# A change to a kernel

A Trainium2 kernel in raw Bass. Each change is traced through the code before it is run; then its result is given, and at the end why.

## The inputs

The reference program's inputs, by name, type and shape:

~~~text
x: float32 [1354, 128]
adj: float32 [1354, 1354]
L0_gnn_W: float32 [128, 128]
L0_gnn_B: float32 [128]
L0_ffn_Wg: float32 [128, 8]
L0_ffn_bg: float32 [8]
L0_ffn_bias: float32 [8]
L0_ffn_W1: float32 [8, 128, 256]
L0_ffn_b1: float32 [8, 256]
L0_ffn_W2: float32 [8, 256, 128]
L0_ffn_b2: float32 [8, 128]
L1_gnn_gat_W: float32 [3, 128, 128]
L1_gnn_gat_a: float32 [3, 256, 1]
L1_gnn_edge_Wih: float32 [384, 128]
L1_gnn_edge_Whh: float32 [384, 128]
L1_gnn_edge_bih: float32 [384]
L1_gnn_edge_bhh: float32 [384]
L1_gnn_node_Wih: float32 [384, 128]
L1_gnn_node_Whh: float32 [384, 128]
L1_gnn_node_bih: float32 [384]
L1_gnn_node_bhh: float32 [384]
L1_ffn_router_w: float32 [8, 128]
L1_ffn_w1: float32 [8, 341, 128]
L1_ffn_w2: float32 [8, 128, 341]
L1_ffn_w3: float32 [8, 341, 128]
~~~

## The kernel

This version passes the check below. Parts that the changes do not touch are left out, as marked.

~~~python
from contextlib import ExitStack
import concourse.bass as bass
from concourse import mybir
F32 = mybir.dt.float32
F32R = mybir.dt.float32r
BF16 = mybir.dt.bfloat16
I32 = mybir.dt.int32
ALU = mybir.AluOpType
ACT = mybir.ActivationFunctionType
AX = mybir.AxisListType
P = 128
N = 1354
T = -(-N // P)
NP = T * P
CW = 512
C = -(-N // CW)
E = 8
H0 = 256
M0 = H0 // P
H1 = 341
HIDDEN = E * H1
def hidden_tiles():
    out = []
    for first, last in ((0, 3), (3, 6), (6, 8)):
        out += [(a, min(P, last * H1 - a)) for a in range(first * H1, last * H1, P)]
    return out
HT = hidden_tiles()
M1 = len(HT)
HT_EXPERTS = [(a // H1, (a + r - 1) // H1) for a, r in HT]
HT_MIXED = [m for m in range(M1) if HT_EXPERTS[m][0] != HT_EXPERTS[m][1]]
HT_NEW = [m == 0 or HT_EXPERTS[m] != HT_EXPERTS[m - 1] for m in range(M1)]
HT_SET = [sum(HT_NEW[:m + 1]) - 1 for m in range(M1)]
SETS1 = HT_SET[-1] + 1
SET_END = [max(m for m in range(M1) if HT_SET[m] == i) + 1 for i in range(SETS1)]
K = 3
SIGN = -(1 << 31)
PARTS = 3
BUCKET = 104.0
BUCKETS = 40
BELOW = 832.0
ABOVE = 16.0
ROUND = 12582912.0
HUGE = 1.0e38
NO_EDGE = -9.0e15
def rows(t):
    return min(P, N - t * P)
def width(c):
    return min(CW, N - c * CW)
def cols(c):
    return slice(c * CW, c * CW + width(c))
# ... lines 51 to 57 stand in the diff
RINGM = 4
RING1 = 5
W2_PARTS = [(0, 4, P), (4, 7, P), (7, 8, HT[7][1]), (8, 12, P), (12, 15, P), (15, 16, HT[15][1]), (16, 20, P), (20, 21, P),
            (21, 22, HT[21][1])]
STAGE = 2 * H1
UNITS_C = -(-T // 2)
UNITS = C * UNITS_C
RINGY = 7
RINGT = 2
def unit(g):
# ... lines 68 to 101 stand in the diff
LN_AT = {key: n for n, key in enumerate(LN_ORDER)}
MAIN_PE = {
    (0, 0): [("spread", 3)], (0, 1): [("spread", 4)], (0, 2): [("spread", 5)], (0, 3): [("turned", 1)], (0, 4): [("spread", 6), ("gates", 0, 1)],
    (0, 5): [("spread", 7)], (0, 6): [("spread", 8)], (0, 7): [("turned", 2)], (0, 9): [("mid", 0, 1)], (1, 7): [("gates", 0, 2)],
    (1, 10): [("mid", 0, 2)], (2, 1): [("turned", 3)], (2, 9): [("turned", 4)], (2, 10): [("turned", 5), ("gates", 1, 0)], (3, 3): [("mid", 1, 0)],
    (3, 10): [("turned", 6)], (4, 0): [("turned", 7)], (4, 4): [("turned", 8), ("mean", 3, 0)], (4, 7): [("var", 3, 0)], (4, 10): [("logits", 3)],
    (6, 4): [("gates", 1, 1)], (6, 6): [("turn", 3), ("mid", 1, 1)], (7, 4): [("mean", 3, 1)], (7, 8): [("var", 3, 1)], (8, 5): [("logits", 4)]}
MAIN_DVE = {
    (0, 0): [("blend", 0, 0)], (0, 4): [("add", 0, 0)], (1, 0): [("mid", 0, 1)], (1, 4): [("blend", 0, 1)], (1, 6): [("add", 0, 1)],
    (1, 7): [("top", 1)], (2, 0): [("share", 1)], (2, 1): [("rest", 1, 0)], (2, 2): [("rest", 1, 1)], (2, 4): [("mid", 0, 2)],
    (2, 6): [("blend", 0, 2)], (2, 7): [("add", 0, 2)], (2, 10): [("top", 2)], (3, 3): [("share", 2)], (3, 4): [("rest", 2, 0)],
    (3, 8): [("mid", 1, 0)], (3, 10): [("rest", 2, 1)], (4, 1): [("blend", 1, 0)], (4, 4): [("add", 1, 0)], (4, 8): [("center", 3, 0)],
    (5, 0): [("scale", 3, 0)], (5, 7): [("scores", 3)], (6, 4): [("shares", 3), ("ranks", 3)], (6, 6): [("weights", 3)], (6, 7): [("turn", 3)],
    (6, 9): [("mid", 1, 1)], (7, 2): [("blend", 1, 1)], (7, 4): [("add", 1, 1)], (7, 6): [("center", 3, 1)], (8, 5): [("scale", 3, 1)],
    (8, 7): [("scores", 4)], (8, 10): [("shares", 4)]}
MAIN_ACT = [
    ("spread", 3), ("spread", 4), ("spread", 5), ("turned", 1), ("spread", 6), ("spread", 7), ("gates", 0, 1), ("spread", 8), ("new", 0, 1),
    ("turned", 2), ("gates", 0, 2), ("factor", 1), ("part", 1, 0), ("part", 1, 1), ("part", 1, 2), ("turned", 3), ("new", 0, 2), ("turned", 4),
    ("factor", 2), ("support", 0), ("gates", 1, 0), ("part", 2, 0), ("turned", 5), ("part", 2, 1), ("new", 1, 0), ("part", 2, 2), ("table",),
    ("turned", 6), ("turned", 7), ("turned", 8), ("center", 3, 0), ("var", 3, 0), ("rank", 3), ("support", 1), ("table", "tanh"), ("gates", 1, 1),
    ("new", 1, 1), ("center", 3, 1), ("table",), ("var", 3, 1), ("rank", 4)]
PE1 = {0: [("gates", 1, 2)], 1: [("mid", 1, 2)], 9: [("turn", C + 1)], 12: [("mean", 3, 2)], 16: [("var", 3, 2)],
       28: [("logits", C + 2)], 36: [("turn", C + 2)]}
ACT1 = {0: [("gates", 1, 2)], 1: [("new", 1, 2)], 14: [("center", 3, 2)], 17: [("table",), ("var", 3, 2)],
        30: [("table",), ("rank", C + 2)]}
DVE1 = {0: [("mid", 1, 2)], 1: [("blend", 1, 2)], 2: [("add", 1, 2)], 5: [("ranks", C + 1)], 7: [("weights", C + 1)],
        9: [("turn", C + 1)], 13: [("center", 3, 2)], 18: [("scale", 3, 2)], 29: [("scores", C + 2)], 31: [("shares", C + 2)],
        32: [("ranks", C + 2)], 34: [("weights", C + 2)], 37: [("turn", C + 2)]}
GBUF = 5
SPLIT_AFTER = 4 * T + 5
THREE = 6
def build(nc, xT_d, adjT_d, W_d, B_d, Wg_d, bg_d, bias_d, W1_d, b1_d, W2_d, b2_d,
          gW_d, gWT_d, ga_d, eWih_d, eWhh_d, ebih_d, ebhh_d, nWih_d, nWhh_d, nbih_d, nbhh_d,
          rw_d, w1_d, w3_d, w2_d, out_d, rows_d):
    with ExitStack() as ctx:
        def sb(name, shape, dt=F32):
            return ctx.enter_context(nc.sbuf_tensor(name, shape, dt))
        def sem(name):
            return ctx.enter_context(nc.semaphore(name))
        def place(slot, bytes_, variants):
            out = []
            for variant in variants:
                used = 0
                with ExitStack() as inner:
                    for name, shape, dt in variant:
                        tensor = inner.enter_context(nc.sbuf_tensor(name, shape, dt))
                        if not name.startswith("pad"):
                            out.append(tensor)
                        n = 2 if dt == BF16 else 4
                        for d in shape[1:]:
                            n *= d
                        used += n
                assert used <= bytes_, (slot, used, bytes_)
            sb(slot, [P, bytes_ // 4])
            return out
        xT = sb("xT", [P, N])
        zT = sb("zT", [P, NP])
        gruw = sb("gruw", [P, 2, 3 * P])
        (regL, regLr) = place("slotL", 6 * CW * 4, [
            [("regL", [P, 6 * CW], F32)],
            [("regLr", [P, 6 * CW], F32R)],
        ])
        regR = sb("regR", [P, 1030])
        ident = sb("ident", [P, P])
        sel6 = sb("sel6", [P, 6])
        sel16f = sb("sel16f", [P, E])
        sel16 = sb("sel16", [P, E], F32R)
        tri = sb("tri", [P, E, E])
        one = sb("one", [P, 1])
        zero = sb("zero", [P, 1])
        meanw = sb("meanw", [P, 1])
        eps = sb("eps", [P, 1])
        above = sb("above", [P, 1])
        tiny = sb("tiny", [P, 1])
        rowW = sb("rowW", [1, P])
        cmat = sb("cmat", [P, P])
        gate_bias = sb("gate_bias", [P, 2, E])
        rstd = sb("rstd", [P, 3, T])
        gru_b = sb("gru_b", [P, 2, 2, 3])
        gru_c = sb("gru_c", [P, 2, 4])
        b1c = sb("b1c", [P, E * M0])
# ... lines 183 to 206 left out
        (W1hi, W1lo, W2s, hr_ring, GT0, Wl0, Wg, wcat, gWT, b2x, b2hi, b2lo, nsT, ge, pr_ring, stage, z3hi, z3lo, prr_ring) = place("slotC", 46144, [
            [("W1hi", [P, E, H0], F32R), ("W1lo", [P, E, H0], F32R), ("W2s", [P, E, M0, P], F32),
             ("hr_ring", [P, RING0, CW], F32), ("GT0", [P, 2, CW], F32R), ("Wl0", [P, P], F32), ("Wg", [P, E], F32),
# ... lines 210 to 242 left out
        rank = regR[:, 0:2 * 4 * E * E].rearrange("p (i n) -> p i n", i=2)
# ... lines 244 to 296 left out
        bk = [ctx.enter_context(nc.psum_tensor(f"bank{i}", [P, CW], F32)) for i in range(8)]
        B_SIDE = bk[0]
        B_GNN, B_Y0 = bk[2], bk[3]
        B_GATE = [bk[4], bk[1]]
# ... lines 301 to 319 left out
        def unit_rows(g):
            _, a, _ = unit(g)
            return rows(a)
        def unit_adj(g):
            c, a, k = unit(g)
            return adjT[0:rows(a), a:a + k, cols(c)]
        def unit_y(g):
            c, a, k = unit(g)
            return y_units[0:rows(a), g % RINGY, 0:k, 0:width(c)]
        def unit_t(g):
            c, a, k = unit(g)
            return t_units[0:rows(a), g % RINGT, 0:k, 0:width(c)]
        names = """x_in adjT_in0 adjT_in1 adjT_in2 adjT_first0 adjT_first1 adjT_first2 wts0_in gate_in W1_in ffn0_in gat_in gru_in node_in
# ... lines 333 to 338 left out
            logits_ps logits_read route_d route_e route_step gates_set gt_ps gt_set
            gate_ps h_ps h_relu h_gated y_mm v_ps v_set htok_ps htok_set hw_ps hw_set u18_set
# ... lines 341 to 345 left out
            w13_hi w13_lo w2_hi w2_split h1_ps h3_ps s_silu s_gated m_set m_hi m_lo y1_mm rows_out gate_in4""".split()
        s = {n: sem(n) for n in names}
        def at(eng, name, value):
            if value > 0:
                eng.wait_ge(s[name], value)
# ... lines 351 to 359 left out
        def _(sp):
# ... lines 361 to 378 left out
            sp.dma_start(gate_bias[:, 0, :], bg_d.to_broadcast([P, E])).then_inc(s["gate_in"], 16)
            sp.dma_start(gate_bias[:, 1, :], bias_d.to_broadcast([P, E])).then_inc(s["gate_in"], 16)
# ... lines 381 to 414 left out
            def gate_rows(c):
                w = width(c)
                sp.wait_ge(s["gt_set"], C + c + 1)
                sp.dma_start(rows_d[c * E:(c + 1) * E, 0:w], GT1[0:E, cols(c)]).then_inc(s["rows_out"], 16)
                sp.wait_ge(s["rows_out"], 16 * (c + 1))
            def gate_load(n):
# ... lines 421 to 427 left out
                for e, a, b in gate_loads(n):
                    sp.dma_start(gate_buf(n)[a:b, :, :], halves(rows_d[c * E + e:c * E + e + 1, 0:w].to_broadcast([b - a, w]), w)
# ... lines 430 to 445 left out
        def _(pool):
# ... lines 447 to 479 left out
            pool.tensor_copy(GT0[:, :, :].rearrange("p i n -> p (i n)"), zero[:, 0:1].to_broadcast([P, 2 * CW])).then_inc(s["pad_zero"], 1)
# ... lines 481 to 515 left out
        def _(act):
# ... lines 517 to 522 left out
            def ln_rsqrt(l, c):
# ... lines 524 to 528 left out
                nc.scalar.activation(y, v, ACT.Exp, scale=-0.5).then_inc(s["ln_y0"], 1)
                at(act, "ln_y0", n + 1)
                nc.scalar.activation(v, y, ACT.Square).then_inc(s["ln_y2"], 1)
            def rec_square(g):
                c, a, _ = unit(g)
# ... lines 534 to 544 left out
            def rec_first(g):
                act.wait_ge(s["rec_log"], g + 1)
                nc.scalar.activation(unit_y(g), unit_y(g), ACT.Exp, scale=-0.5).then_inc(s["rec_set"], 1)
# ... lines 548 to 550 left out
            def sensitivity(g):
                at(act, "sens_arg", g + 1)
                nc.scalar.activation(unit_y(g), unit_y(g), ACT.Exp, scale=-2.0).then_inc(s["sens_exp"], 1)
# ... lines 554 to 564 left out
            def negative_part(t):
# ... lines 566 to 568 left out
                nc.scalar.activation(junk[0:r, t % 2, :], adjT[0:r, t, :], ACT.Relu, scale=-1.0,
# ... lines 570 to 574 left out
            def side(task):
                kind = task[0]
                if kind == "sq":
                    rec_square(task[1])
                elif kind == "ln":
                    rec_log(task[1])
                elif kind == "inv":
                    rec_first(task[1])
                elif kind == "arg":
                    argument(task[1])
                elif kind == "exp":
                    sensitivity(task[1])
                elif kind == "center":
                    ln_square(*task[1:])
                elif kind == "var":
                    ln_rsqrt(*task[1:])
                elif kind == "rank":
# ... lines 592 to 594 left out
                elif kind == "neg":
                    negative_part(task[1])
                elif kind == "htok":
                    h_tokens(task[1])
                elif kind == "hw":
# ... lines 600 to 606 left out
            def rows_y0():
                act.wait_ge(s["rows_act"], 1)
                nc.scalar.activation(rstd[:, 1, :], rstd[:, 0, :], ACT.Exp, scale=-0.5).then_inc(s["rows_act"], 1)
# ... lines 610 to 670 left out
            for q in range(TILES0):
                c, e, m = q // (E * M0), q // M0 % E, q % M0
# ... lines 673 to 675 left out
                nc.scalar.activation(hr_ring[:, q % RING0, 0:w], B_H[q % 3][:, 0:w], ACT.Relu,
                                     bias=b1c[:, e * M0 + m:e * M0 + m + 1]).then_inc(s["h_relu"], 1)
                for task in ACT0.get(q, []):
                    side(task)
            side(("center", 2, C - 1))
            side(("var", 2, C - 1))
            side(("htok", C - 1))
            for t in tiles(C - 1):
                side(("hw", t))
            act.preload_act_table_set("exp_and_others")
            at(act, "nr_set", 1)
            nc.scalar.activation(regR[:, 712:745], bq[:, 2, :], ACT.Exp, scale=-1.0).then_inc(s["g_set"], 1)
# ... lines 688 to 690 left out
            def gates(n, c):
# ... lines 692 to 697 left out
                nc.scalar.activation(tr[:, 0:w], b_r[:, 0:w], ACT.Tanh, scale=0.5, bias=gru_c[:, n, 0:1]).then_inc(s["gru_t"], 1)
                nc.scalar.activation(tz[:, 0:w], b_z[:, 0:w], ACT.Tanh, scale=0.5, bias=gru_c[:, n, 1:2]).then_inc(s["gru_t"], 1)
# ... lines 700 to 721 left out
            def bucket_factor(c):
# ... lines 723 to 725 left out
                nc.scalar.activation(d, d, ACT.Exp, scale=BUCKET, bias=above[:, 0:1]).then_inc(s["x_exp"], 1)
            def spread_copy(i):
# ... lines 728 to 734 left out
                nc.scalar.activation(spread[:, k, cols(c)], bank, ACT.Relu, scale=-1.0, bias=one[0:PARTS * BUCKETS, 0:1]).then_inc(s["spread_set"], 1)
# ... lines 736 to 784 left out
            with act.If(general == 1):
# ... lines 786 to 788 left out
                for c in range(C):
# ... lines 790 to 793 left out
                    if c < 2:
# ... lines 795 to 797 left out
                        for task in [("center", 3, c), ("table",), ("var", 3, c), ("rank", C + c)]:
# ... lines 799 to 801 left out
        def _(pe):
# ... lines 803 to 811 left out
            def ln_mean(l, c):
# ... lines 813 to 815 left out
                nc.tensor.matmul(ln_bank(l, c)[:, 0:w], meanw[:, 0:1].to_broadcast([P, P]), xT[:, cols(c)],
                                 start=True, stop=True).then_inc(s["ln_mean"], 1)
            def ln_var(l, c):
# ... lines 819 to 821 left out
                nc.tensor.matmul(ln_bank(l, c)[:, 0:w], meanw[:, 0:1].to_broadcast([P, P]), ln_buffers(l, c)[1],
                                 start=True, stop=True).then_inc(s["ln_var"], 1)
            def sums(g):
                c, a, k = unit(g)
# ... lines 826 to 837 left out
            def logits(n):
# ... lines 839 to 845 left out
            def turn(n):
                l, c = divmod(n, C)
                at(pe, "gates_set", n + 1)
                take_side("gt_set", n + 1)
                for i, t in enumerate(tiles(c)):
                    mm = nc.tensor.transpose(B_SIDE[0:16, i * P:(i + 1) * P], g16[:, i, :].bitcast(F32), ident[:, :])
                mm.then_inc(s["gt_ps"], 1)
            def h_tokens(c):
                at(pe, "ln_z", LN_AT[2, c] + 1)
                take_side("htok_set", c + 1)
                for i, t in enumerate(tiles(c)):
                    mm = nc.tensor.transpose(B_SIDE[:, i * P:(i + 1) * P], zT[:, t * P:(t + 1) * P], ident[:, :])
                mm.then_inc(s["htok_ps"], 1)
            def score_weights():
                pe.wait_ge(s["gat_in"], 48)
                take_side("v_set", 1)
                for k in range(K):
                    mm = nc.tensor.matmul(B_SIDE[:, 2 * k:2 * k + 2], gWT[:, k, :], ga[:, 2 * k:2 * k + 2], start=True, stop=True)
                mm.then_inc(s["v_ps"], 1)
            def head_products(t):
                take_side("hw_set", 2 * (t + 1))
                nc.tensor.matmul(B_SIDE[:, 0:K * P + 6], zT[:, t * P:(t + 1) * P], wcat[:, :],
                                 start=True, stop=True).then_inc(s["hw_ps"], 1)
            def side(task):
                kind = task[0]
                if kind == "unit":
                    sums(task[1])
                elif kind == "mean":
                    ln_mean(*task[1:])
                elif kind == "var":
                    ln_var(*task[1:])
                elif kind == "logits":
                    logits(task[1])
                elif kind == "turn":
                    turn(task[1])
                elif kind == "htok":
                    h_tokens(task[1])
                elif kind == "hw":
                    head_products(task[1])
                elif kind == "v":
                    score_weights()
            pe.wait_ge(s["const_set"], CONSTS)
            pe.wait_ge(s["zpad_set"], 3)
            pe.wait_ge(s["x_in"], 16)
            for c in range(C):
                nc.tensor.matmul(B_CENTER[c][:, 0:width(c)], cmat[:, :], xT[:, cols(c)], start=True, stop=True).then_inc(s["center_ps"], 1)
            pe.wait_ge(s["wts0_in"], 32)
            nc.tensor.matmul(B_SIDE[:, 0:P], cmat[:, :], Wl0[:, :], start=True, stop=True)
            nc.tensor.matmul(B_SIDE[:, P:2 * P], one[0:1, 0:1].to_broadcast([1, P]), rowW[0:1, 0:P], start=True, stop=True).then_inc(s["wc0_ps"], 1)
            def messages(c):
                for i, t in enumerate(tiles(c)):
                    mm = nc.tensor.matmul(B_MSG[c][0:rows(t), i * P:(i + 1) * P], xT[:, t * P:t * P + rows(t)], Wc[:, :], start=True, stop=True)
                mm.then_inc(s["msg_ps"], 1)
            for c in range(C):
                pe.wait_ge(s["square_set"], c + 1)
                for t in tiles(c):
                    mm = nc.tensor.matmul(B_ROWS[:, t:t + 1], squares[:, t * P:(t + 1) * P], meanw[:, 0:1], start=True, stop=True)
            mm.then_inc(s["rows_ps"], 1)
            pe.wait_ge(s["wc0_set"], 2)
            messages(0)
            messages(1)
            messages(2)
            sums(0)
            sums(1)
            for g in range(2, UNITS_C):
                sums(g)
            side(("mean", 1, 0))
            side(("var", 1, 0))
            pe.wait_ge(s["ffn0_in"], 80)
            side(("logits", 0))
            at(pe, "W1_lo", 2)
            at(pe, "b2_split", 2)
            at(pe, "sel16_set", 1)
            def down(q):
                c, e, m = q // (E * M0), q // M0 % E, q % M0
                w = width(c)
                if e == 0 and m == 0:
                    at(pe, "x2_ready", c)
                    nc.tensor.matmul(B_Y0[:, 0:w], b2hi[:, :], GT0[:, c % 2, 0:w], start=True, stop=False)
                    nc.tensor.matmul(B_Y0[:, 0:w], b2lo[:, :], GT0[:, c % 2, 0:w], start=False, stop=False)
# ... lines 926 to 931 stand in the diff
                if e == 0 and m == 0:
                    at(pe, "z_split", c + 1)
                    if q == 0:
                        at(pe, "msg_set", C)
                at(pe, "h_relu", q - 2)
                exact(B_H[q % 3][:, 0:w], (W1hi[:, e, m * P:(m + 1) * P], W1lo[:, e, m * P:(m + 1) * P]),
# ... lines 938 to 948 stand in the diff
                down(q)
            def neighbours(j):
                r = rows(j)
                at(pe, "offdiag_set", j + 1)
                at(pe, "htok_set", j // 4 + 1)
                for c in range(C):
                    ns = nc.tensor.matmul(B_NS[c][:, 0:width(c)], hTok[0:r, j, :], adjT[0:r, j, cols(c)],
                                          start=(j == 0), stop=(j == T - 1))
                    if j == T - 1:
                        ns.then_inc(s["ns_mm"], 1)
            def scores(j):
                r = rows(j)
                if j == 0:
                    at(pe, "x2_ready", C)
                at(pe, "u18_set", 2 * (j // 4 + 1))
                at(pe, "mask_set", j + 1)
                for c in range(C):
                    mm = nc.tensor.matmul(B_E18[c][0:18, 0:width(c)], u18[0:r, j, 0, :], masks[0:r, j, cols(c)],
                                          start=(j == 0), stop=(j == T - 1))
                if j == T - 1:
                    mm.then_inc(s["e18_mm"], 1)
            side(("mean", 2, C - 1))
            for j in range(8):
                scores(j)
            side(("var", 2, C - 1))
            neighbours(0)
            side(("htok", C - 1))
            for i, t in enumerate(tiles(C - 1)):
                side(("hw", t))
                neighbours(1 + i)
            for j in range(8, T):
                scores(j)
            at(pe, "neg_max", 1)
            take_side("flag_set", 1)
            nc.tensor.matmul(B_SIDE[0:1, 0:1], negtot[:, 0:1], one[:, 0:1], start=True, stop=True).then_inc(s["neg_ps"], 1)
            neighbours(4)
            neighbours(5)
            at(pe, "flag_set", 1)
            any_negative = pe.value_load(flag[0:1, 0:1], min_val=0, max_val=1)
            at(pe, "e18_set", C)
            with pe.If(any_negative == 1):
                for j in range(T):
                    r = rows(j)
                    at(pe, "nmask_set", j + 1)
                    for c in range(C):
                        mm = nc.tensor.matmul(B_E18[c][0:18, 0:width(c)], u18[0:r, j, 1, :], masks[0:r, j, cols(c)],
                                              start=(j == 0), stop=(j == T - 1))
                mm.then_inc(s["nmask_used"], 1)
                at(pe, "ne18_set", C)
            for t in range(T):
                r = rows(t)
                mm = nc.tensor.matmul(B_COL[0:r, t * 6:(t + 1) * 6], e18[:, t * P:t * P + r], sel6[0:18, :], start=True, stop=True)
            mm.then_inc(s["col_ps"], 1)
            for j in range(6, T):
                neighbours(j)
            at(pe, "gen_max", 1)
            take_side("flag_set", 2)
            nc.tensor.matmul(B_SIDE[0:1, 0:1], gen[:, 0:1], one[:, 0:1], start=True, stop=True).then_inc(s["gen_ps"], 1)
            def new_product(n, c):
                w = width(c)
                nc.tensor.matmul(GRU_BANK[n][c][3][:, 0:w], gruw[:, 1, 2 * P:3 * P], zT[:, cols(c)], start=True, stop=True
                                 ).then_inc(s["gru_nh"], 1)
            def diagonal(n, c):
                for i, t in enumerate(tiles(c)):
                    r = rows(t)
                    mm = nc.tensor.matmul(GRU_BANK[n][c][4][:, i * P:i * P + r], dcol[0:r, t:t + 1].to_broadcast([r, P]),
                                          ident[0:r, 0:r], start=True, stop=True)
                mm.then_inc(s["diag_ps"], 1)
            def gates(n, c):
                w = width(c)
                src = ES[c][:, 0:w] if n else nsT[:, cols(c)]
                b_r, b_z, b_ni, _, _ = GRU_BANK[n][c]
                if n == 0:
                    at(pe, "gru_in", 96)
                    at(pe, "col_set", 1)
                    at(pe, "ns_set", C)
                    at(pe, "x_edge", c)
                else:
                    at(pe, "node_in", 32)
                    at(pe, "es_set", c + 1)
# ... lines 1029 to 1039 left out
            def gat_side(task):
# ... lines 1041 to 1048 left out
                else:
                    if task == ("logits", C):
# ... lines 1051 to 1062 left out
            def spread_onehot(i):
# ... lines 1064 to 1069 left out
                for n, t in enumerate(tiles(c)):
                    r = rows(t)
                    source = bins[0:r, t * K + k:t * K + k + 1].to_broadcast([r, PARTS * BUCKETS])
# ... lines 1073 to 1105 left out
            def slow_top(h):
# ... lines 1107 to 1113 left out
                for a in range(0, w, P):
                    n = min(P, w - a)
                    mm = nc.tensor.matmul(B_RDEN[:, a:a + n], one[0:n, 0:1].to_broadcast([n, P]), pr_ring[0:n, 3, a:a + n],
                                          start=True, stop=True)
                mm.then_inc(s["slow_m"], 1)
            def slow_total(h):
                at(pe, "slow_den", h + 1)
                nc.tensor.matmul(B_MROW[:, 0:width(h // K)], one[:, 0:1].to_broadcast([P, P]), pr_ring[:, 4, 0:width(h // K)],
# ... lines 1122 to 1183 left out
            with pe.If(general == 1):
# ... lines 1185 to 1187 left out
                for c in range(C):
# ... lines 1189 to 1193 left out
                    if c < 2:
                        gates(1, c)
                        mid(1, c)
                        for task in [("mean", 3, c), ("var", 3, c), ("logits", C + c), ("turn", C + c)][:4 - c]:
# ... lines 1198 to 1201 left out
        def _(dve):
# ... lines 1203 to 1207 left out
            def ln_scale(l, c):
# ... lines 1209 to 1218 left out
                if l in (1, 3):
                    hi, lo = (zhi[:, c % 2, 0:w], zlo[:, c % 2, 0:w]) if l == 1 else (z3hi[:, cols(c)], z3lo[:, cols(c)])
                    k = c + (C if l == 3 else 0)
                    if l == 1:
                        at(dve, "h_ps", (c - 1) * E * M0)
# ... lines 1224 to 1249 left out
            step = [0]
            def link(ins):
                step[0] += 1
                ins.then_inc(s["route_step"], 1)
                dve.wait_ge(s["route_step"], step[0])
            def x1(c):
# ... lines 1256 to 1262 left out
            def route_scores(n):
# ... lines 1264 to 1266 left out
                if l == 0:
                    at(dve, "bgs_set", 1)
                    nc.vector.tensor_tensor(L, read, gate_bias[:, 0, :].unsqueeze(1).to_broadcast([P, k, E]), ALU.add).then_inc(s["logits_read"], 1)
# ... lines 1270 to 1274 left out
                nc.vector.tensor_tensor(D, L, m1.unsqueeze(2).to_broadcast([P, k, E]), ALU.subtract).then_inc(s["route_d"], 1)
            def route_shares(n):
                l, k, L, D, X, G, m1, m2 = route_views(n)
                if l:
# ... lines 1279 to 1281 left out
                    link(nc.vector.tensor_tensor(L, X, m2.unsqueeze(2).to_broadcast([P, k, E]), ALU.mult))
            def route_ranks(n):
                l, k, L, D, X, G, m1, m2 = route_views(n)
                g4 = [rank[:, i, 0:k * E * E].rearrange("p (t e f) -> p t e f", t=k, e=E) for i in range(2)]
                other = L.unsqueeze(2).to_broadcast([P, k, E, E])
                own = L.unsqueeze(3).to_broadcast([P, k, E, E])
                link(nc.vector.tensor_tensor(g4[0], other, own, ALU.is_gt))
                link(nc.vector.tensor_tensor(g4[1], other, own, ALU.is_ge))
                link(nc.vector.tensor_tensor(g4[1], g4[1], tri[:, :, :].unsqueeze(1).to_broadcast([P, k, E, E]), ALU.mult))
                link(nc.vector.tensor_tensor(g4[0], g4[0], g4[1], ALU.max))
                link(nc.vector.tensor_reduce(G, g4[0], AX.X, ALU.add))
            def route_gates(n):
# ... lines 1294 to 1303 left out
                if l:
                    at(dve, "gt_ps", n)
                    nc.vector.tensor_tensor(g16[:, 0:k, 0:E].bitcast(F32), G, m2.unsqueeze(2).to_broadcast([P, k, E]), ALU.mult
                                            ).then_inc(s["gates_set"], 1)
                    return
                link(nc.vector.tensor_tensor(G, G, m2.unsqueeze(2).to_broadcast([P, k, E]), ALU.mult))
# ... lines 1310 to 1317 left out
            def turned(n):
# ... lines 1319 to 1322 left out
                if l == 0:
                    at(dve, "pad_zero", 2)
                    at(dve, "gate_ps", (c - 1) * E)
                    nc.vector.tensor_copy(GT0[0:16, c % 2, 0:w], B_SIDE[0:16, 0:w]).then_inc(s["gt_set"], 1)
                else:
                    nc.vector.tensor_copy(GT1[0:E, cols(c)], B_SIDE[0:E, 0:w]).then_inc(s["gt_set"], 1)
# ... lines 1329 to 1340 left out
            def row_diagonal(t):
                r = rows(t)
                at(dve, "dcol_set", t)
                nc.vector.tensor_tensor_reduce(rank[0:r, 0, 0:r], adjT[0:r, t, t * P:t * P + r], ident[0:r, 0:r], 1.0, 0.0,
# ... lines 1345 to 1351 left out
            def x2(c):
                at(dve, "y_mm", (c + 1) * E * M0)
                nc.vector.tensor_tensor(xT[:, cols(c)], xT[:, cols(c)], B_Y0[:, 0:width(c)], ALU.add).then_inc(s["x2_ready"], 1)
            def side(task):
                kind = task[0]
                if kind == "x2":
                    x2(task[1])
                elif kind == "sign":
# ... lines 1360 to 1362 left out
                elif kind == "step":
                    newton_step(task[1])
                elif kind == "cut":
                    cutoff(task[1])
                elif kind == "x1":
                    x1(task[1])
                elif kind == "center":
                    ln_center(*task[1:])
                elif kind == "scale":
                    ln_scale(*task[1:])
                elif kind == "rank":
                    route(task[1])
                elif kind == "turn":
                    turned(task[1])
                elif kind == "split":
                    split_u(task[1])
                elif kind == "mask":
                    positive(task[1])
                elif kind == "diag":
# ... lines 1382 to 1404 left out
            nc.vector.tensor_copy(sel16[:, :], sel16f[:, :]).then_inc(s["sel16_set"], 1)
# ... lines 1406 to 1442 left out
            x1(0)
# ... lines 1444 to 1456 left out
            for q in range(TILES0):
                c, e, m = q // (E * M0), q // M0 % E, q % M0
                w = width(c)
                at(dve, "gate_ps", q // M0 + 1)
                at(dve, "h_relu", q + 1)
                hr = hr_ring[:, q % RING0, 0:w]
                nc.vector.tensor_tensor(hr, hr, B_GATE[q // M0 % 2][:, 0:w], ALU.mult).then_inc(s["h_gated"], 1)
                for task in DVE0.get(q, []):
                    side(task)
            x2(C - 1)
            side(("center", 2, C - 1))
# ... lines 1468 to 1472 left out
            side(("scale", 2, C - 1))
# ... lines 1474 to 1578 left out
            def bucket_weights():
                oh = onehot.rearrange("p (n b) -> p n b", b=BUCKETS)
                number = bucket_no[:, :].unsqueeze(1).to_broadcast([P, T * K, BUCKETS])
                link(nc.vector.tensor_tensor(oh, number, bq[:, 1, :].unsqueeze(2).to_broadcast([P, T * K, BUCKETS]), ALU.is_equal))
                for i in range(PARTS):
                    g4 = gpart[:, i, :].rearrange("p (t k) -> p t k", t=T).unsqueeze(3).to_broadcast([P, T, K, BUCKETS])
# ... lines 1585 to 1601 left out
            def bucket_top(c):
                a, b, n, shape, sums, x, d, top = group(c)
                number = bucket_no[:, :].unsqueeze(1).to_broadcast(shape)
# ... lines 1605 to 1608 left out
                nc.vector.tensor_tensor(d, x, top.unsqueeze(2).to_broadcast(shape), ALU.subtract).then_inc(s["d_set"], 1)
            def bucket_share(c):
# ... lines 1611 to 1617 left out
                whole = den.unsqueeze(2).to_broadcast(shape)
# ... lines 1619 to 1655 left out
            start = step[0]
            with dve.If(general == 0):
# ... lines 1658 to 1675 left out
                between = step[0]
                experts()
            leave = step[0]
            step[0] = start
# ... lines 1680 to 1694 left out
            with dve.If(general == 1):
# ... lines 1696 to 1700 left out
                for h in range(C * K):
# ... lines 1702 to 1739 left out
                    if k == K - 1 and c < 2:
# ... lines 1741 to 1743 left out
                        for task in [("center", 3, c), ("scale", 3, c), ("scores", C + c), ("shares", C + c)]:
                            gat_side(task)
                        if c == 0:
                            for task in [("ranks", C), ("weights", C), ("turn", C)]:
                                gat_side(task)
                for _ in range(between - step[0]):
                    link(nc.vector.memset(gen[:, :], 0.0))
                experts()
            step[0] = leave
# ... lines 1753 to 1799 left out
~~~

## The check

Each version is built for the chip and then run in the instruction-level simulator with its race detector on. The run must end, and the outputs must be finite and agree with the reference within bounds. A version can fail by a data race, a semaphore race, a deadlock, NaN or inf, wrong values, a read of memory that it has not written, or a refusal by the build. The simulator fills memory that was never written with NaN and refuses most reads of bytes that still belong to an earlier tile.

## Change 1, to the kernel above

~~~diff
--- before.py
+++ after.py
@@ -51,7 +51,8 @@
 def tiles(c):
     return range(c * CW // P, min(T, (c + 1) * CW // P))
 TILES0 = C * E * M0
-LAG0 = 3
+LAG0 = 4
+GATE_LAG = 2
 RING0 = 6
 TILES1 = C * M1
 LAG1 = 4
@@ -68,34 +69,34 @@
     c, u = divmod(g, UNITS_C)
     return c, 2 * u, min(2, T - 2 * u)
 PE0 = {
-    0: [("turn", 0)], 1: [("v",)], 3: [("unit", 6)], 4: [("unit", 7)], 6: [("unit", 8)], 7: [("unit", 9)], 11: [("unit", 10), ("unit", 11)],
-    12: [("mean", 1, 1)], 13: [("var", 1, 1)], 15: [("logits", 1)], 16: [("turn", 1)], 18: [("unit", 12)], 19: [("mean", 2, 0)],
-    20: [("var", 2, 0), ("unit", 13)], 22: [("unit", 14)], 23: [("unit", 15)], 24: [("unit", 16), ("unit", 17)], 26: [("mean", 1, 2)],
-    28: [("var", 1, 2)], 30: [("logits", 2)], 32: [("turn", 2), ("htok", 0)], 33: [("hw", 0)], 34: [("hw", 1)], 35: [("hw", 2)], 36: [("hw", 3)],
-    37: [("mean", 2, 1)], 38: [("var", 2, 1)], 41: [("htok", 1)], 42: [("hw", 4)], 43: [("hw", 5)], 45: [("hw", 6)], 46: [("hw", 7)]}
+    2: [("turn", 0), ("v",)], 3: [("unit", 6)], 4: [("unit", 7)], 6: [("unit", 8)], 7: [("unit", 9)], 11: [("unit", 10), ("unit", 11)],
+    12: [("mean", 1, 1)], 13: [("var", 1, 1)], 15: [("logits", 1)], 18: [("turn", 1), ("unit", 12)], 20: [("unit", 13)], 21: [("mean", 2, 0)],
+    22: [("var", 2, 0), ("unit", 14)], 23: [("unit", 15)], 24: [("unit", 16), ("unit", 17)], 26: [("mean", 1, 2)], 28: [("var", 1, 2)],
+    30: [("logits", 2)], 32: [("htok", 0)], 33: [("hw", 0)], 34: [("turn", 2), ("hw", 1)], 35: [("hw", 2)], 36: [("hw", 3)], 37: [("mean", 2, 1)],
+    38: [("var", 2, 1)], 41: [("htok", 1)], 42: [("hw", 4)], 43: [("hw", 5)], 45: [("hw", 6)], 46: [("hw", 7)]}
 ACT0 = {
     0: [("sq", 9), ("ln", 9), ("arg", 7), ("exp", 7), ("inv", 9)], 2: [("arg", 8), ("sq", 10), ("ln", 10), ("inv", 10)], 3: [("exp", 8)],
     4: [("arg", 9), ("exp", 9)], 5: [("sq", 11), ("ln", 11), ("inv", 11)], 6: [("sq", 12), ("arg", 10), ("ln", 12), ("exp", 10), ("inv", 12)],
     7: [("arg", 11)], 8: [("exp", 11), ("sq", 13), ("ln", 13), ("inv", 13)], 12: [("center", 1, 1)], 13: [("var", 1, 1)], 14: [("neg", 0)],
     15: [("rank", 1), ("sq", 14), ("ln", 14), ("inv", 14)], 16: [("sq", 15), ("ln", 15), ("inv", 15)], 17: [("arg", 12), ("exp", 12)],
-    18: [("sq", 16), ("arg", 13), ("ln", 16), ("exp", 13), ("inv", 16)],
-    19: [("center", 2, 0), ("sq", 17), ("arg", 14), ("ln", 17), ("exp", 14), ("inv", 17)], 20: [("arg", 15), ("exp", 15), ("neg", 1)],
-    21: [("var", 2, 0), ("arg", 16), ("exp", 16), ("neg", 2)], 22: [("arg", 17), ("exp", 17)], 23: [("neg", 3), ("neg", 4)], 25: [("neg", 5)],
-    26: [("neg", 6)], 27: [("center", 1, 2), ("neg", 7)], 28: [("var", 1, 2), ("neg", 8)], 31: [("rank", 2), ("neg", 9)], 32: [("htok", 0)],
-    33: [("hw", 0), ("neg", 10)], 34: [("hw", 1)], 35: [("hw", 2)], 36: [("hw", 3)], 37: [("center", 2, 1)], 38: [("var", 2, 1)], 39: [("htok", 1)],
-    41: [("hw", 4)], 43: [("hw", 5)], 45: [("hw", 6)], 46: [("hw", 7)]}
+    18: [("sq", 16), ("arg", 13), ("ln", 16), ("exp", 13), ("inv", 16)], 19: [("sq", 17), ("arg", 14), ("ln", 17), ("exp", 14), ("inv", 17)],
+    20: [("arg", 15), ("exp", 15), ("neg", 1)], 21: [("center", 2, 0), ("arg", 16), ("exp", 16), ("neg", 2)], 22: [("arg", 17), ("exp", 17)],
+    23: [("var", 2, 0), ("neg", 3), ("neg", 4)], 25: [("neg", 5)], 26: [("neg", 6)], 27: [("center", 1, 2), ("neg", 7)],
+    28: [("var", 1, 2), ("neg", 8)], 31: [("rank", 2), ("neg", 9)], 32: [("htok", 0)], 33: [("hw", 0), ("neg", 10)], 34: [("hw", 1)], 35: [("hw", 2)],
+    36: [("hw", 3)], 37: [("center", 2, 1)], 38: [("var", 2, 1)], 39: [("htok", 1)], 41: [("hw", 4)], 43: [("hw", 5)], 45: [("hw", 6)],
+    46: [("hw", 7)]}
 DVE0 = {
     0: [("sign", 8), ("cut", 7), ("mult", 8)], 1: [("step", 8), ("sign", 9)], 2: [("v",), ("mult", 9)], 3: [("step", 9), ("cut", 8)],
     4: [("sign", 10), ("mult", 10), ("step", 10)], 5: [("cut", 9)], 6: [("sign", 11), ("mult", 11), ("step", 11)], 7: [("cut", 10)],
     8: [("sign", 12), ("mult", 12)], 9: [("cut", 11), ("step", 12)], 10: [("sign", 13), ("mult", 13)],
     11: [("x1", 1), ("center", 1, 1), ("step", 13)], 13: [("scale", 1, 1)], 15: [("rank", 1), ("sign", 14), ("turn", 1)],
-    16: [("cut", 12), ("mult", 14)], 17: [("cut", 13), ("x2", 0)], 18: [("step", 14), ("sign", 15)],
-    19: [("center", 2, 0), ("mult", 15), ("step", 15), ("sign", 16)], 20: [("mult", 16), ("cut", 14), ("step", 16)],
-    21: [("cut", 15), ("sign", 17), ("mult", 17)], 22: [("scale", 2, 0), ("step", 17), ("cut", 16)], 23: [("diag", 0), ("cut", 17)],
-    25: [("x1", 2), ("center", 1, 2), ("diag", 1)], 26: [("diag", 2)], 27: [("diag", 3), ("diag", 4), ("diag", 5)], 28: [("scale", 1, 2)],
-    29: [("diag", 6), ("diag", 7)], 30: [("rank", 2), ("diag", 8), ("turn", 2)], 31: [("diag", 9), ("diag", 10)], 32: [("mask", 0)],
-    33: [("x2", 1), ("mask", 1)], 34: [("mask", 2)], 35: [("mask", 3)], 36: [("mask", 4)], 37: [("center", 2, 1)], 38: [("scale", 2, 1)],
-    39: [("mask", 5)], 40: [("split", 0), ("mask", 6), ("mask", 7)], 42: [("mask", 8)], 43: [("mask", 9)], 46: [("split", 1)], 47: [("mask", 10)]}
+    16: [("cut", 12), ("mult", 14)], 17: [("cut", 13)], 18: [("step", 14), ("sign", 15)], 19: [("x2", 0), ("mult", 15), ("step", 15), ("sign", 16)],
+    20: [("mult", 16), ("cut", 14), ("step", 16)], 21: [("cut", 15), ("sign", 17), ("mult", 17), ("center", 2, 0)], 22: [("step", 17), ("cut", 16)],
+    23: [("diag", 0), ("cut", 17), ("scale", 2, 0)], 25: [("x1", 2), ("center", 1, 2), ("diag", 1)], 26: [("diag", 2)],
+    27: [("diag", 3), ("diag", 4), ("diag", 5)], 28: [("scale", 1, 2)], 29: [("diag", 6), ("diag", 7)], 30: [("rank", 2), ("diag", 8), ("turn", 2)],
+    31: [("diag", 9), ("diag", 10)], 32: [("mask", 0)], 33: [("mask", 1)], 34: [("mask", 2)], 35: [("x2", 1), ("mask", 3)], 36: [("mask", 4)],
+    37: [("center", 2, 1)], 38: [("scale", 2, 1)], 39: [("mask", 5)], 40: [("split", 0), ("mask", 6), ("mask", 7)], 42: [("mask", 8)],
+    43: [("mask", 9)], 46: [("split", 1)], 47: [("mask", 10)]}
 LN_ORDER = [(1, 0)]
 LN_ORDER += [x[1:] for q in range(C * E * M0) for x in PE0.get(q, []) if x[0] == "mean"]
 LN_ORDER += [(2, C - 1)] + [(3, c) for c in range(C)]
@@ -926,6 +927,13 @@
                 at(pe, "h_gated", q + 1)
                 nc.tensor.matmul(B_Y0[:, 0:w], W2s[:, e, m, :], hr_ring[:, q % RING0, 0:w], start=False,
                                  stop=(e == E - 1 and m == M0 - 1)).then_inc(s["y_mm"], 1)
+            def gate(q):
+                c, e = q // (E * M0), q // M0 % E
+                w = width(c)
+                at(pe, "gt_set", c + 1)
+                at(pe, "h_gated", (q // M0 - 1) * M0)
+                nc.tensor.matmul(B_GATE[q // M0 % 2][:, 0:w], sel16[:, e:e + 1].to_broadcast([P, P]), GT0[:, c % 2, 0:w],
+                                 start=True, stop=True).then_inc(s["gate_ps"], 1)
             for q in range(TILES0):
                 c, e, m = q // (E * M0), q // M0 % E, q % M0
                 w = width(c)
@@ -938,11 +946,10 @@
                       (zhi[:, c % 2, 0:w], zlo[:, c % 2, 0:w]), True, True).then_inc(s["h_ps"], 1)
                 for task in PE0.get(q, []):
                     side(task)
-                if m == 0:
-                    at(pe, "gt_set", c + 1)
-                    at(pe, "h_gated", (q // M0 - 1) * M0)
-                    nc.tensor.matmul(B_GATE[q // M0 % 2][:, 0:w], sel16[:, e:e + 1].to_broadcast([P, P]), GT0[:, c % 2, 0:w],
-                                     start=True, stop=True).then_inc(s["gate_ps"], 1)
+                if q >= GATE_LAG and (q - GATE_LAG) % M0 == 0:
+                    gate(q - GATE_LAG)
+                if q == TILES0 - 1:
+                    gate(q - 1)
                 if q >= LAG0:
                     down(q - LAG0)
             for q in range(TILES0 - LAG0, TILES0):
~~~

### Trace

**Step 1. Hunks in order.**
- Constants: `LAG0` goes from 3 to 4, and `GATE_LAG = 2` is new. `RING0` stays 6 and `TILES0` is 3·8·2 = 48.
- `PE0`: turn 0 moves 0→2, v 1→2, turn 1 16→18, unit 13 20 (unchanged), mean(2,0) 19→21, var(2,0) 20→22, turn 2 32→34. Touches `B_SIDE`, the LN banks, `B_GNN`.
- `ACT0`: center(2,0) 19→21, var(2,0) 21→23.
- `DVE0`: x2(0) 17→19, center(2,0) 19→21, scale(2,0) 22→23, x2(1) 33→35.
- A new PE function `gate(q)` holds the old matmul and waits; it touches `B_GATE`, `GT0`, `gate_ps`.
- The loop calls `gate(q - 2)` on even q from 2, and `gate(46)` at q = 47, after the side tasks and before `down`.

**Step 2. Are all gates issued once, and in order?** `q >= GATE_LAG and (q - GATE_LAG) % M0 == 0` gives gate(0) at q=2, gate(2) at 4, up to gate(44) at 46. The line `if q == TILES0 - 1: gate(q - 1)` gives gate(46). That is 24 increments, as before. Inside, c and e come from the lagged q, so GT0's half is right.

**Step 3. Are the gate banks free?** gate(q) for pair k waits `h_gated` >= 2(k-1), so pair k-2 has been multiplied, which is the last reader of bank k%2. For gate(16), k = 8, the wait is 14. The overwrite is ordered.

**Step 4. Does the ring survive the longer lag?** PE iteration q calls down(q-4), reading slot (q-4)%6. Relu q reuses the slot of tile q-6, whose down is issued at PE iteration q-2. H tile q needs only `at(pe, "h_relu", q - 2)`. Down(q-6) needs the multiply of q-6, whose gate is issued at q-4 or earlier. The bare pipeline advances. The ACT ring wait is in lines left out, but a wait on the y product of q-6 would be met. The tail loop starts from `TILES0 - LAG0` = 44, and iteration 47 did down(43), so no tile is lost.

**Step 5. The start.** PE iterations 0 and 1 now issue h(0), h(1) without turn(0). At q=2 h(2) is issued, then turn(0) waits `gates_set` 1, then v waits for the side bank, then gate(0) waits `gt_set` 1. No turn 0 stands in `DVE0`, so it lies in the left-out lines before the DVE loop. The h tiles 0 to 2 need no relu, as `h_relu` q-2 is at most 0. B_H's banks and their earlier readers are not shown, so nothing is claimed against them; q = 0 still waits for `msg_set` C.

**Step 6. Which DVE iterations depend on which PE iterations?** Before its side tasks, DVE iteration q executes `at(dve, "gate_ps", q // M0 + 1)`. Formerly the gate of an even q was issued in PE iteration q. Now it is issued in q+2, and after that iteration's `side(task)` calls. Thus side tasks of DVE iterations q and q+1 (q even) cannot start until PE has passed its side tasks of iteration q+2. Any PE side task at or before q+2 that needs one of them closes a cycle. The pairs are checked in order.

**Step 7. Units 7 to 11.** Cut 7 sits at DVE 0, after gate(0) at PE 2; unit 7 is at PE 4. Cut 8 at DVE 3 follows gate(2) at PE 4; unit 8 is at PE 6. Cut 9 at DVE 5 follows gate(4) at PE 6; unit 9 is at PE 7. Cut 11 at DVE 9 follows gate(8) at PE 10; unit 11 is at PE 11. All these advance.

**Step 8. Mean(1,1) at PE 12.** DVE 11 lists `("x1", 1), ("center", 1, 1)`. Its first wait is `gate_ps` >= 11//2+1 = 6. The sixth increment is gate(10), issued at PE 12. PE 12 first runs `("mean", 1, 1)`, whose matmul reads `xT[:, cols(c)]` for c=1. The layer norm is of the residual that x1(1) forms after units 6 to 11, so the mean must wait for x1(1). The body of x1 and lines 813 to 815 are left out. If the wait is there, as this data flow demands, PE waits for x1(1), x1(1) for `gate_ps` 6, and gate(10) stands behind the mean on the same in-order queue. Formerly gate(10) went out at PE 10, and this was free.

**Step 9. Is there a second, independent instance?** Turn 1 was moved: DVE 15 waits `gate_ps` 8 = gate(14) at PE 16, and PE turn(1) is at 18, before gate(16), which needs `gt_set` 2. That closes well. Next in PE 18 is unit 12. Cut 12 is at DVE 16, which waits `gate_ps` 9 = gate(16), issued after unit 12 in the same PE 18. The chain sq, step, exp, cut, unit puts the sum last, so this is again a cycle. X2(0) at DVE 19 waits `y_mm` 16, given by down(15) at PE 19, and precedes down(16) at PE 20; that one holds.

**Step 10. Var(2,0) at PE 22.** It reads `ln_buffers(l, c)[1]`, the squares that ACT 21 makes from the centered values of DVE 21. DVE 21 waits `gate_ps` 11 = gate(20), issued at PE 22 after the var. Mean(1,2) at PE 26 against x1(2) at DVE 25 repeats step 8: `gate_ps` 13 = gate(24), issued behind it.

**Step 11. Could a cycle be escaped?** Only if the PE side tasks had no wait on their inputs, which would be an unordered read of `xT` against the DVE write. The kernel passed with a race detector, and the hunks change no wait inside `ln_mean`. PE cannot skip the blocked wait: its sole reordering is pulling weight loads ahead, and matmuls stay in program order.

**Step 12. Weighing.** Gate count, gate banks and ring close. The side schedule does not: at PE 12 the mean of the second column block precedes the gate that lets DVE reach x1(1). The stop holds on every schedule and comes before any numerical result. The residual doubt lies in the left-out wait lines. The forecast is a deadlock, met first around tile 12.

Verdict before the run: it deadlocks (chance of passing: 6 in 100).

### Result

The version deadlocked.

~~~text
DeadlockException: Deadlock detected!
simulate(): machine quiescent with 6 timeline(s) still parked — deadlock:
  Core 0: DVE waits for PE, PE waits for DVE.
  The program has branches, so an instruction said to be still to come may never run.
  Core 0: DVE is stuck at I-6618 (EventSemaphore, just before kernel.py:1470): gate_ps (Sem171) is 5 and must be >= 6. PE I-2626 (Matmult, kernel.py:935) would add 1, but comes 3 instructions after I-2622, where PE is stuck; 18 more instructions would add to it.
  Core 0: PE is stuck at I-2622 (EventSemaphore, just before kernel.py:817): x1_ready (Sem159) is 1 and must be >= 2. DVE I-6629 (TensorTensor, kernel.py:1264) would add 1, but comes 7 instructions after I-6618, where DVE is stuck; 1 more instruction would add to it.
  Core 0: PL is stuck at I-291 (EventSemaphore, just before kernel.py:488): w_ready (Sem157) is 12 and must be >= 18. DVE I-6696 (TensorScalarPtr, kernel.py:1255) would add 1, but comes 46 instructions after I-6618, where DVE is stuck; 5 more instructions would add to it.
  Core 0: SP is stuck at I-84 (DMACopy, kernel.py:405): x2_ready (Sem160) is 0 and must be >= 3. DVE I-6716 (TensorTensor, kernel.py:1361) would add 1, but comes 58 instructions after I-6618, where DVE is stuck; 2 more instructions would add to it.
  Core 0: ACT is stuck at I-819 (Activation, kernel.py:523): ln_xc (Sem133) is 1 and must be >= 2. DVE I-6631 (TensorTensor, kernel.py:1214) would add 1, but comes 8 instructions after I-6618, where DVE is stuck; 10 more instructions would add to it.
~~~

## Trying a fix

Step 8 found it: DVE holds at `gate_ps` 5 of 6, PE at `x1_ready` 1 of 2 in `ln_mean`. Steps 9 and 10 name its siblings. The repair tried here issues each lagged gate before that iteration's side tasks, with each turn one iteration earlier, since gates await `gt_set`.

~~~diff
--- before.py
+++ after.py
@@ -70,8 +70,8 @@
     return c, 2 * u, min(2, T - 2 * u)
 PE0 = {
-    2: [("turn", 0), ("v",)], 3: [("unit", 6)], 4: [("unit", 7)], 6: [("unit", 8)], 7: [("unit", 9)], 11: [("unit", 10), ("unit", 11)],
-    12: [("mean", 1, 1)], 13: [("var", 1, 1)], 15: [("logits", 1)], 18: [("turn", 1), ("unit", 12)], 20: [("unit", 13)], 21: [("mean", 2, 0)],
+    1: [("turn", 0)], 2: [("v",)], 3: [("unit", 6)], 4: [("unit", 7)], 6: [("unit", 8)], 7: [("unit", 9)], 11: [("unit", 10), ("unit", 11)],
+    12: [("mean", 1, 1)], 13: [("var", 1, 1)], 15: [("logits", 1)], 17: [("turn", 1)], 18: [("unit", 12)], 20: [("unit", 13)], 21: [("mean", 2, 0)],
     22: [("var", 2, 0), ("unit", 14)], 23: [("unit", 15)], 24: [("unit", 16), ("unit", 17)], 26: [("mean", 1, 2)], 28: [("var", 1, 2)],
-    30: [("logits", 2)], 32: [("htok", 0)], 33: [("hw", 0)], 34: [("turn", 2), ("hw", 1)], 35: [("hw", 2)], 36: [("hw", 3)], 37: [("mean", 2, 1)],
+    30: [("logits", 2)], 32: [("htok", 0)], 33: [("turn", 2), ("hw", 0)], 34: [("hw", 1)], 35: [("hw", 2)], 36: [("hw", 3)], 37: [("mean", 2, 1)],
     38: [("var", 2, 1)], 41: [("htok", 1)], 42: [("hw", 4)], 43: [("hw", 5)], 45: [("hw", 6)], 46: [("hw", 7)]}
 ACT0 = {
@@ -945,10 +945,10 @@
                 exact(B_H[q % 3][:, 0:w], (W1hi[:, e, m * P:(m + 1) * P], W1lo[:, e, m * P:(m + 1) * P]),
                       (zhi[:, c % 2, 0:w], zlo[:, c % 2, 0:w]), True, True).then_inc(s["h_ps"], 1)
-                for task in PE0.get(q, []):
-                    side(task)
                 if q >= GATE_LAG and (q - GATE_LAG) % M0 == 0:
                     gate(q - GATE_LAG)
                 if q == TILES0 - 1:
                     gate(q - 1)
+                for task in PE0.get(q, []):
+                    side(task)
                 if q >= LAG0:
                     down(q - LAG0)
~~~

Gate(10), gate(16), gate(20) and gate(24) now precede mean(1,1), unit 12, var(2,0) and mean(1,2), so DVE can feed each. The turns at 1, 17 and 33 precede gates 0, 16 and 32, issued at 2, 18 and 34. Counts and both lags stay. The new risk is side-bank order around turn 2 and htok 0, whose release waits are left out; every printed producer still comes early enough, so a pass is likely. Chance of passing: 85 in 100.

The patched version passed the check.

The run confirms that lagged gates issued before the side tasks, with the turns at 1, 17 and 33, end the deadlock; no chip ran it. The patch cures the fault and keeps `GATE_LAG = 2` and `LAG0 = 4`. It gives up one of the two iterations by which the change had moved each turn later, and the gates' place behind the side tasks. Moving the blocked side tasks one iteration later would be another place to mend. No hunk was tested alone; side-bank order still rests on left-out lines.

## Why change 1 failed

The rule is that waits between in-order queues must not form a cycle. It follows from the code and the message. The Trainium skill's page "Debugging Trainium Hangs" names unsatisfiable semaphore waits as a cause of hangs, and its TensorE page lets only weight loads move ahead. Before the change, `if m == 0:` issued each gate in its own iteration, ahead of the next iteration's side tasks. After it, gate(10) stood behind mean(1,1) in PE iteration 12; that mean waits for x1(1), which DVE reaches only after its wait for gate(10). A chip would hang as well (not run).

The trace in hindsight. The forecast was right, and step 8 decided it. One slip is in step 6: "Now it is issued in q+2" fails for the last pair, since `gate(46)` goes out at 47, as steps 1 and 2 say. Another is in step 4: "H tile q needs only" leaves out `z_split`, which is awaited where e and m are 0. Neither touches the finding. Step 8 rested on left-out lines for the x1 wait; the message settles it. Steps 9 and 10 name further likely cycles, not reached, since the stop comes earlier. The patched version has none of them: gate(16) comes before unit 12 at 18, gate(20) before var(2,0) at 22, and gate(24) before the mean at 26. Steps 4 and 5 left ring and start waits to unseen lines.

To carry over. When a producing matmul is delayed in an in-order PE loop, list every PE side task that now precedes it. Then check whether any waits, directly or through further engines, for work that an engine does only after waiting for that matmul.
